# A change to a kernel

A Trainium2 kernel in raw Bass. Each change is traced through the code before it is run; then its result is given, and at the end why.

## The kernel

This version passes the check below. Parts that the changes do not touch are left out, as marked.

~~~python
import math
from contextlib import ExitStack
import concourse.bass as bass
from concourse import mybir
from concourse.bass import ds
F32 = mybir.dt.float32
F16 = mybir.dt.float16
BF16 = mybir.dt.bfloat16
I32 = mybir.dt.int32
U32 = mybir.dt.uint32
ALU = mybir.AluOpType
ACT = mybir.ActivationFunctionType
AX = mybir.AxisListType
PHASES = ("ffn", "attn0", "ffn", "moe", "attn1", "moe")
def macaron_block(nc: bass.Bass, ins, out, phases):
    tokens = ins["L0_attn_tokens"]
    NB, SEQ, D = tokens.shape
    P = 128
    TOK = NB * SEQ
    NT = TOK // P
    TPB = SEQ // P
    CH = 512
    NCH = TOK // CH
    TPC = CH // P
    INNER = ins["L0_attn_Wq"].shape[1]
    HEADS = ins["L0_attn_Wg"].shape[1]
    DH = INNER // HEADS
    PAIRS = HEADS // 2
    ITEMS = NB * PAIRS
    DFF = ins["L0_ffn_W1"].shape[0]
    FB = DFF // P
    EXPERTS, _, H = ins["L1_ffn_W1"].shape
    HB = H // P
    TOPK = 2
    ETILES = (TOPK * TOK + EXPERTS * (P - 1)) // P
    W_UP = 64.0
    LN_EPS = 1e-5
    RMS_EPS = 2.0 ** -23
    Q_UP = W_UP * DH ** -0.5
    EXP_LIFT = 4.0
    NEG = -1e30
    assert (P, CH, 2 * DH, TPC, TPB, HB) == (128, 512, 128, 4, 4, 4) and D == P
    ctx = ExitStack()
    with ctx:
        def sb(name, shape, dt):
            return ctx.enter_context(nc.sbuf_tensor(name, shape, dt))
        def sem(name):
            return ctx.enter_context(nc.semaphore(name))
        X = sb("X", [P, NT, D], F32)
        XN = sb("XN", [P, NT, D], F32)
        XTh = sb("XTh", [P, TOK], F16)
        XTl = sb("XTl", [P, TOK], F16)
        T32 = sb("T32", [P, CH], F32)
        ident = sb("ident", [P, P], F32)
        identh = sb("identh", [P, P], F16)
        identb = sb("identb", [P, P], BF16)
        mask_qk = sb("mask_qk", [P, P], BF16)
        mask_kq = sb("mask_kq", [P, P], BF16)
        ones32 = sb("ones32", [P, P], F32)
        onesh = sb("onesh", [P, P], F16)
        sel = sb("sel", [P, P], F16)
        before = sb("before", [P, P], F16)
        neghalf = sb("neghalf", [P, NT], F32)
        bst = sb("bst", [P, NT, 6], F32)
        mv = sb("mv", [P, NT, 2], F32)
        rstd = sb("rstd", [P, NT], F32)
        pw = sb("pw", [P, 4, NT], F32)
        b1c = sb("b1c", [P, FB], F32)
        b2h = sb("b2h", [P, D], F32)
        bout = sb("bout", [P, D], F32)
        normw = sb("normw", [P, 1], F32)
        gamma = sb("gamma", [P, 1], F32)
        beta = sb("beta", [P, 1], F32)
        bgate = sb("bgate", [P, EXPERTS], F32)
        F1 = sb("F1", [P, FB, P], F16)
        F2 = sb("F2", [P, FB, D], F16)
        fsm = sb("fsm", [P, 2, 4], F32)
        WQh = sb("WQh", [P, INNER], F16)
        WQl = sb("WQl", [P, INNER], F16)
        WKh = sb("WKh", [P, INNER], F16)
        WKl = sb("WKl", [P, INNER], F16)
        WVh = sb("WVh", [P, INNER], F16)
        WVl = sb("WVl", [P, INNER], F16)
        WOh = sb("WOh", [P, PAIRS, D], F16)
        WOl = sb("WOl", [P, PAIRS, D], F16)
        WGh = sb("WGh", [P, HEADS], F16)
# ... lines 87 to 101 left out
        ARENA = 19712
        arena = sb("arena", [P, ARENA], F32)
        used = [0]
        def carve(shape, dt):
            size = math.prod(shape)
            words = size if dt in (F32, I32, U32) else size // 2
            at = used[0]
            used[0] += words
            assert used[0] <= ARENA, used[0]
            v = arena[:, at:at + words]
            if dt != F32:
                v = v.bitcast(dt)
            names = "abcdef"[:len(shape)]
            if len(shape) > 1:
                v = v.rearrange(f"p ({' '.join(names)}) -> p {' '.join(names)}",
                                **{c: s for c, s in zip(names, shape)})
            return v
        h32 = carve([2, CH], F32)
        HH = carve([2, FB, CH], F16)
        HL = carve([2, FB, CH], F16)
        used[0] = 0
        RING = 4
        QKh = carve([RING, 2, CH], F16)
        QKl = carve([RING, 2, CH], F16)
        VH = carve([RING, TPB, 2, DH + 2], F16)
        VL = carve([RING, TPB, 2, DH], F16)
        PCOLS = 1280
        P32 = carve([2, PCOLS], F32)
        PH = carve([2, 2, PCOLS], F16)
        PL = carve([2, 2, PCOLS], F16)
        NM = carve([2, CH], F16)
        MX = carve([TPB, 2, DH], F16)
        O32 = carve([TPB, 2, DH], F32)
        OTh = carve([CH], F16)
        OTl = carve([CH], F16)
        osc = carve([2, 2, TPB], F32)
        used[0] = 0
        XSs = carve([NT, TOPK, 2, D], F16)
        XSt = carve([ETILES, 2 * D], F16)
        Gy = XSs.rearrange("p a b c d -> p (a b c d)").bitcast(F32)
        used[0] = NT * TOPK * D + ETILES * D
        logits = carve([NT, EXPERTS], F32)
        top8 = carve([NT, 8], F32)
        idx8 = carve([NT, 8], U32)
        idxf = carve([TOPK, NT], F32)
        hot = carve([TOPK, NT, EXPERTS], F32)
        hoth = carve([NT, EXPERTS], F16)
        prod = carve([TOPK, NT, EXPERTS], F32)
        wts = carve([4, NT], F32)
        posf = carve([TOPK, NT], F32)
        posi = carve([TOPK, NT], I32)
        cnt_i = carve([2, EXPERTS], I32)
        cnt = carve([4, EXPERTS], F32)
        cum = carve([EXPERTS, EXPERTS], F32)
        tile_e8 = carve([ETILES, EXPERTS], F32)
        tile_e = carve([2, 64], F32)
        tile_ei = carve([64], I32)
        XTt = carve([2, 2, P], F16)
        SA = carve([2, H], F32)
        G32 = carve([2, H], F32)
        GH = carve([2, HB, P], F16)
        GL = carve([2, HB, P], F16)
        YS = carve([2, D], F32)
        ps = ctx.enter_context(nc.psum_tensor("ps", [P, 8, CH], F32))
        x_sorted = nc.dram_tensor("x_sorted", (ETILES * P, 2 * D), F16).ap()
        y_sorted = nc.dram_tensor("y_sorted", (ETILES * P, D), F32).ap()
# ... lines 168 to 207 left out
        s_mx_ps = sem("mx_ps")
        s_mx_red = sem("mx_red")
        s_nm_ps = sem("nm_ps")
        s_nm_sb = sem("nm_sb")
# ... lines 212 to 242 left out
        def stored(m, parity):
            return m * ((ETILES + 1 - parity) // 2)
        def stepper(eng, chain):
            n = [0]
            def step(ins):
                n[0] += 1
                ins.then_inc(chain, 1)
                eng.wait_ge(chain, n[0])
            return step
# ... lines 252 to 280 left out
        NPIECE = len(pieces)
        def stage_as(i):
            src, cols = pieces[i][0], pieces[i][1]
            s = stage[:, i % 2, 0:cols]
            if len(src.shape) == 3:
                return s.rearrange("p (a b) -> p a b", a=src.shape[1])
            if len(src.shape) == 4:
                return s.rearrange("p (a b c) -> p a b c", a=src.shape[1], b=src.shape[2])
            return s
        LAGS = (0, 1, 2, 3, 4)
        def items(t):
            return tuple(t - lag if 0 <= t - lag < ITEMS else None for lag in LAGS)
        def seq_of(j):
            return j // PAIRS
        def run_items(body):
            for t in range(ITEMS + LAGS[-1]):
                body(t)
        MAX_UNITS = (((3, 0),), ((2, 0), (0, 3 * P)), ((1, 0),))
        EXP_UNITS = (((0, 0),), ((1, 0), (3, 3 * P)), ((2, 0),))
        UNIT_AT = (0, CH, 2 * CH)
        UNIT_W = (CH, CH, 2 * P)
        KEY_AT = {k: UNIT_AT[u] + at for u, unit in enumerate(EXP_UNITS) for k, at in unit}
        def run_tiles(eng, m, stages):
            def turn(t, par):
                for k, f in enumerate(stages):
                    if f is None:
                        continue
                    if isinstance(t, int):
                        if 0 <= t - k < ETILES:
                            f(t - k, (t - k) % 2, ETILES * m + t - k)
                    else:
                        f(t - k if k else t, (par - k) % 2, t + (ETILES * m - k))
# ... lines 313 to 321 left out
        def second_weights(i):
            bank = ps[:, 4 + i % 2, :]
            if i < 6:
                h_, l_, up = ((WQh, WQl, Q_UP), (WKh, WKl, W_UP), (WVh, WVl, W_UP))[i // 2]
                c = CH * (i % 2)
                return h_[:, c:c + CH], l_[:, c:c + CH], bank, up
            c = 4 * (i - 6)
            return WOh[:, c:c + 4], WOl[:, c:c + 4], bank.rearrange("p (c n) -> p c n", c=4), W_UP
        block = ctx.enter_context(nc.Block())
        @block.sync
        def _(sp):
# ... lines 333 to 348 left out
            for ph, n in plan:
# ... lines 350 to 356 left out
                if ph == "moe":
                    m = n["moe"]
                    sp.wait_ge(s_xs_sent, 16 * TOPK * NT * (m + 1))
                    sp.wait_ge(s_zero_in, 16)
                    sp.dma_start(XSt, x_sorted.rearrange("(t p) d -> p t d", p=P)).then_inc(s_xs_in, 16)
                    base = ETILES * m
                    with sp.Fori(0, ETILES // 2) as i:
                        for k in range(2):
                            sp.wait_ge(s_y_sb, i * 2 + (base + k + 1))
                            sp.dma_start(y_sorted[ds(i * (2 * P) + k * P, P), :], YS[:, k, :]).then_inc(s_y_out[k], 16)
                    for t in range(ETILES // 2 * 2, ETILES):
                        sp.wait_ge(s_y_sb, base + t + 1)
                        sp.dma_start(y_sorted[t * P:(t + 1) * P, :], YS[:, t % 2, :]).then_inc(s_y_out[t % 2], 16)
            sp.wait_ge(s_x_done, len(plan))
            sp.dma_start(out.rearrange("b (t p) d -> p (b t) d", p=P), X[:]).then_inc(s_out_done, 16)
            sp.wait_ge(s_out_done, 16)
        @block.gpsimd
        def _(pool):
            g = nc.gpsimd
            step = stepper(pool, s_pool_step)
            g.memset(ones32[:], 1.0)
            g.memset(onesh[:], 1.0)
            step(g.memset(sel[:], 0.0))
            step(g.memset(sel[0:1], 1.0))
            step(g.memset(sel[DH:DH + 1], 1.0))
            g.memset(neghalf[:], -0.5)
            g.memset(mask_qk[:], 0.0)
            step(g.memset(mask_kq[:], 0.0))
            g.affine_select(out=ident[:], in_=ones32[:], pattern=[[-1, P]], compare_op=ALU.is_equal, fill=0.0,
                            base=0, channel_multiplier=1)
            g.affine_select(out=before[:], in_=onesh[:], pattern=[[1, P]], compare_op=ALU.is_gt, fill=0.0,
                            base=0, channel_multiplier=-1)
            g.affine_select(out=mask_qk[:], in_=mask_qk[:], pattern=[[-1, P]], compare_op=ALU.is_ge, fill=NEG,
                            base=0, channel_multiplier=1)
            step(g.affine_select(out=mask_kq[:], in_=mask_kq[:], pattern=[[1, P]], compare_op=ALU.is_ge, fill=NEG,
                                 base=0, channel_multiplier=-1))
            g.tensor_copy(identh[:], ident[:])
            g.iota(iota_e[:], pattern=[[0, NT], [1, EXPERTS]], base=0, channel_multiplier=0,
                   allow_small_or_imprecise_dtypes=True)
            g.iota(iota_t[:], pattern=[[1, ETILES], [0, EXPERTS]], base=0, channel_multiplier=0,
                   allow_small_or_imprecise_dtypes=True)
            step(g.memset(upto[:], 1.0))
            g.affine_select(out=upto[:], in_=upto[:], pattern=[[1, EXPERTS], [-1, EXPERTS]], compare_op=ALU.is_ge,
                            fill=0.0, base=0, channel_multiplier=0)
            step(g.tensor_copy(identb[:], ident[:]))
            pool.wait_ge(s_small_in, 16 * 7)
            step(g.tensor_scalar(b2h[:], b2h[:], 0.5, None, ALU.mult))
            g.tensor_scalar(small[:, 4:5], b2h[:, 0:1], 0.0, None, ALU.mult).then_inc(s_const_pool, 1)
            if "moe" in phases:
                zeros = XTh[:, 0:2 * D]
                step(g.memset(zeros, 0.0))
                g.dma_start(x_sorted.rearrange("(t p) d -> p t d", p=P),
                            zeros.unsqueeze(1).broadcast_to([P, ETILES, 2 * D])).then_inc(s_zero_in, 16)
                pool.wait_ge(s_zero_in, 16)
            def norm(n, twice_normed):
                pool.wait_ge(s_ln_mv, n + 1)
                var = mv[:, :, 1]
                step(g.tensor_scalar(pw[:, 0, :], var, LN_EPS, None, ALU.add))
                if twice_normed is None:
                    g.tensor_tensor(rstd[:], pw[:, 0, :], neghalf[:], ALU.pow).then_inc(s_ln_rstd, 1)
                    return
                step(g.tensor_tensor(pw[:, 1, :], pw[:, 0, :], neghalf[:], ALU.pow))
                step(g.tensor_tensor(pw[:, 2, :], pw[:, 1, :], pw[:, 1, :], ALU.mult))
                step(g.tensor_tensor(pw[:, 3, :], pw[:, 2, :], var, ALU.mult))
                step(g.tensor_scalar(pw[:, 3, :], pw[:, 3, :], twice_normed, None, ALU.add))
                step(g.tensor_tensor(pw[:, 2, :], pw[:, 3, :], neghalf[:], ALU.pow))
                g.tensor_tensor(rstd[:], pw[:, 1, :], pw[:, 2, :], ALU.mult).then_inc(s_ln_rstd, 1)
            based = [0]
            def add_to_x(row, n):
                pool.wait_ge(s_ln_xn, NCH * (n + 1))
                g.tensor_tensor(X[:], X[:], row.unsqueeze(1).broadcast_to([P, NT, D]), ALU.add
                                ).then_inc(s_x_based, 1)
                based[0] += 1
                pool.wait_ge(s_x_based, based[0])
            def ffn(n, f):
                add_to_x(b2h[:], n)
                for u in range(NCH * FB):
                    c = u // FB
                    pool.wait_ge(s_h_relu, NCH * FB * f + u + 1)
                    if c >= 2:
                        pool.wait_ge(s_dn_ps, NCH * f + c - 1)
                    g.tensor_copy(HH[:, c % 2, u % FB, :], h32[:, u % 2, :]).then_inc(s_h_hi, 1)
            def attention(n, a, second):
# ... lines 440 to 442 left out
                base = a * ITEMS
                g.memset(MX, 0.0)
                g.memset(VH, 1.0).then_inc(s_att_set, 1)
                def body(t):
# ... lines 447 to 489 left out
        def _(act):
            a_ = nc.scalar
            for i, (src, cols, view, hi, lo, up) in enumerate(pieces):
                act.wait_ge(s_w_in[i % 2], 16 * (i // 2 + 1))
                a_.activation(hi, view(stage[:, i % 2, 0:cols]), ACT.Copy, scale=up).then_inc(s_w_hi, 1)
            def norm(n, mode):
                for c in range(NCH):
                    act.wait_ge(s_ln_tp, NCH * n + c + 1)
                    o = XTh[:, c * CH:(c + 1) * CH]
                    if mode == "plain":
                        ins_ = a_.activation(o, ps[:, c % 2, :], ACT.Copy)
                    elif mode == "scaled":
                        ins_ = a_.activation(o, ps[:, c % 2, :], ACT.Copy, scale=normw[:])
                    else:
                        ins_ = a_.activation(o, ps[:, c % 2, :], ACT.Identity, scale=gamma[:], bias=beta[:])
                    ins_.then_inc(s_ln_hi, 1)
            def ffn(n, f):
                for u in range(NCH * FB):
                    act.wait_ge(s_up_ps, NCH * FB * f + u + 1)
                    if u >= 2:
                        act.wait_ge(s_h_lo, NCH * FB * f + u - 1)
                    a_.activation(h32[:, u % 2, :], ps[:, 2 + u % 2, :], ACT.Relu,
                                  bias=b1c[:, u % FB:u % FB + 1]).then_inc(s_h_relu, 1)
            def attention(n, a, second):
# ... lines 514 to 524 left out
                def body(t):
                    p, m, s, v, o = items(t)
                    def exps(u):
                        j = base + s
                        act.wait_ge(s_st_ps, 3 * j + u + 1)
                        if s >= 1:
                            act.wait_ge(s_pl, 3 * j - 3 + u + 1)
                        a_.activation(P32[:, :, UNIT_AT[u]:UNIT_AT[u] + UNIT_W[u]], ps[:, 4:6, 0:UNIT_W[u]], ACT.Exp
                                      ).then_inc(s_ex_p, 1)
                    def p_high():
                        j = base + s
                        act.wait_ge(s_ex_p, 3 * j + 1)
                        if s >= 2:
                            act.wait_ge(s_av_ps, j - 1)
                        a_.activation(PH[:, s & 1, :, 0:CH], P32[:, :, 0:CH], ACT.Copy).then_inc(s_ph_act, 1)
                    def qk_high():
                        j = base + p
                        act.wait_ge(s_qk_ps, j + 1)
                        if p >= RING:
                            act.wait_ge(s_st_ps, 3 * (j - RING) + 3)
                        a_.activation(QKh[:, p % RING], ps[:, 0:2, :], ACT.Copy, scale=1.0 / W_UP).then_inc(s_qk_hi, 1)
                    def turned_high():
                        j = base + o
                        act.wait_ge(s_ot_ps, j + 1)
                        if o >= 1:
                            act.wait_ge(s_op_ps, j)
                        a_.activation(OTh, ps[:, 7, :], ACT.Copy).then_inc(s_oth_sb, 1)
                    def v_high():
                        j = base + p
                        act.wait_ge(s_v_ps, j + 1)
                        if p >= RING:
                            act.wait_ge(s_av_ps, j - RING + 1)
                        a_.activation(VH[:, p % RING, :, :, 0:DH],
                                      ps[:, 0, :].rearrange("p (a b c) -> p a b c", a=TPB, b=2), ACT.Copy,
                                      scale=1.0 / W_UP).then_inc(s_v_hi, 1)
                    def minus_max():
                        j = base + m
                        act.wait_ge(s_nm_ps, j + 1)
                        if m >= 2:
                            act.wait_ge(s_st_ps, 3 * (j - 2) + 3)
                        a_.activation(NM[:, m & 1], ps[:, 2, 0:CH // 2].bitcast(F16), ACT.Copy, scale=-1.0,
                                      bias=EXP_LIFT).then_inc(s_nm_sb, 1)
                    if s is not None:
# ... lines 568 to 585 left out
                def transposed(t, k, w):
                    act.wait_ge(s_t_ps, w + 1)
                    if not isinstance(t, int) or t >= 2:
                        act.wait_ge(s_ab_ps, w - 1)
                    a_.activation(XTt[:, k], ps[:, 0, 0:2 * P].rearrange("p (a b) -> p a b", a=2), ACT.Copy
                                  ).then_inc(s_t_sb, 1)
                def gate(t, k, w):
                    act.wait_ge(s_ab_ps, w + 1)
                    if not isinstance(t, int) or t >= 2:
                        act.wait_ge(s_g32_rdy, w - 1)
                    a_.activation(SA[:, k, :], ps[:, 1 + k, :], ACT.Silu, scale=1.0 / W_UP).then_inc(s_a_sb, 1)
# ... lines 597 to 606 left out
        def _(dve):
            v_ = nc.vector
            step = stepper(dve, s_dve_step)
            if "ffn" in phases:
                dve.wait_ge(s_f_in, 32)
                for k in range(2):
                    v_.tensor_reduce(fsm[:, k, 0:1], XN[:, FB * k:FB * (k + 1), :], AX.XY, ALU.add,
                                     apply_absolute_value=True).then_inc(s_f_abs, 1)
                dve.wait_ge(s_f_sum, 1)
                for k in range(2):
                    step(v_.tensor_scalar(fsm[:, k, 1:2], ps[:, 0, k:k + 1], 1.0 / (DFF * D), 1e-5, ALU.mult, ALU.add))
                    step(v_.tensor_scalar(fsm[:, k, 2:3], fsm[:, k, 1:2], 0.5, None, ALU.mult))
                    step(v_.tensor_scalar(fsm[:, k, 3:4], fsm[:, k, 1:2], -0.5, None, ALU.mult))
# ... lines 620 to 622 left out
                    v_.scalar_tensor_tensor(w, w, fsm[:, k, 2:3], low, ALU.is_gt, ALU.subtract
                                            ).then_inc(s_f_tern, 1)
                for k, dst in enumerate((F1, F2)):
                    dve.wait_ge(s_f_tp, k + 1)
                    v_.tensor_copy(dst[:].rearrange("p a b -> p (a b)"), ps[:, 1 + k, :]).then_inc(s_f_got, 1)
            for i, (src, cols, view, hi, lo, up) in enumerate(pieces):
                dve.wait_ge(s_w_hi, i + 1)
                v_.scalar_tensor_tensor(lo, view(stage[:, i % 2, 0:cols]), up, hi, ALU.mult, ALU.subtract
                                        ).then_inc(s_w_lo, 1)
            def norm(n, mode):
# ... lines 633 to 648 left out
                for c in range(NCH):
                    dve.wait_ge(s_ln_hi, NCH * n + c + 1)
                    h = XTh[:, c * CH:(c + 1) * CH]
                    l = XTl[:, c * CH:(c + 1) * CH]
                    src = ps[:, c % 2, :]
                    if mode == "plain":
# ... lines 655 to 657 left out
                    else:
                        if c:
                            dve.wait_ge(s_ln_lo, NCH * n + c)
                        step(v_.tensor_scalar(T32[:], src, gamma[:], beta[:], ALU.mult, ALU.add))
                        ins_ = v_.tensor_tensor(l, T32[:], h, ALU.subtract)
                    ins_.then_inc(s_ln_lo, 1)
            def ffn(n, f, np_):
                def x_add(c):
                    dve.wait_ge(s_dn_ps, NCH * f + c + 1)
                    xs = X[:, TPC * c:TPC * (c + 1), :]
                    ins_ = v_.scalar_tensor_tensor(xs, ps[:, 4 + c % 2, :].rearrange("p (t d) -> p t d", t=TPC), 0.5,
                                                   xs, ALU.mult, ALU.add)
                    ins_.then_inc(s_x_att, 1)
                dve.wait_ge(s_x_based, np_)
                for u in range(NCH * FB):
                    c = u // FB
                    dve.wait_ge(s_h_hi, NCH * FB * f + u + 1)
                    v_.tensor_tensor(HL[:, c % 2, u % FB, :], h32[:, u % 2, :], HH[:, c % 2, u % FB, :], ALU.subtract
                                     ).then_inc(s_h_lo, 1)
                    if u % FB == 1 and c >= 1:
                        x_add(c - 1)
                x_add(NCH - 1)
            def attention(n, a, second, xa, np_, fb):
                base = a * ITEMS
                if second:
                    dve.wait_ge(s_x_based, np_)
                    for i in range(8):
                        dve.wait_ge(s_w_hi, NPIECE + i + 1)
                        hi, lo, src, up = second_weights(i)
                        v_.scalar_tensor_tensor(lo, src, up, hi, ALU.mult, ALU.subtract).then_inc(s_w_lo, 1)
                else:
                    dve.wait_ge(s_g_exp, 1)
                    step(v_.tensor_scalar(gates[:], gates[:], 1.0, None, ALU.add))
                dve.wait_ge(s_att_set, a + 1)
                def body(t):
                    p, m, s, v, o = items(t)
                    def maxima(u):
                        j = base + m
                        dve.wait_ge(s_mx_ps, 3 * j + u + 1)
                        if u == 0 and m >= 1:
                            dve.wait_ge(s_nm_ps, j)
                        for i, at in MAX_UNITS[u]:
                            ins_ = v_.tensor_reduce(MX[:, i, :, 0], ps[:, 2:4, at:at + P * (i + 1)], AX.X, ALU.max)
                        ins_.then_inc(s_mx_red, 1)
                    def qk_low():
                        j, r = base + p, p % RING
                        dve.wait_ge(s_qk_hi, j + 1)
                        v_.scalar_tensor_tensor(QKl[:, r], ps[:, 0:2, :], 1.0 / W_UP, QKh[:, r], ALU.mult, ALU.subtract
                                                ).then_inc(s_qk_lo, 1)
                    def turned_low():
                        dve.wait_ge(s_oth_sb, base + o + 1)
                        v_.tensor_tensor(OTl, ps[:, 7, :], OTh, ALU.subtract).then_inc(s_otl_sb, 1)
                    def v_low():
                        r = p % RING
                        dve.wait_ge(s_v_hi, base + p + 1)
                        v_.scalar_tensor_tensor(VL[:, r].rearrange("p a b c -> p (a b) c"),
                                                ps[:, 0, :].rearrange("p (a c) -> p a c", a=2 * TPB), 1.0 / W_UP,
                                                VH[:, r].rearrange("p a b c -> p (a b) c")[:, :, 0:DH],
                                                ALU.mult, ALU.subtract
                                                ).then_inc(s_v_lo, 1)
                    def evacuate():
                        j = base + v
                        dve.wait_ge(s_av_ps, j + 1)
                        o4 = ps[:, 6:8, 0:TPB * (DH + 1)].rearrange("p x (a b) -> p x a b", a=TPB)
                        den = o4[:, :, :, DH]
                        if not second:
                            q = seq_of(v) * TPB
                            h = (v % PAIRS) * 2
                            v_.tensor_tensor(osc[:, 0], den, gates[:, q:q + TPB, h:h + 2].rearrange("p a x -> p x a"),
                                             ALU.mult).then_inc(s_o_f, 1)
                            dve.wait_ge(s_o_f, fb + 2 * v + 1)
                            den = osc[:, 0]
                        v_.reciprocal(osc[:, 1], den).then_inc(s_o_f, 1)
# ... lines 731 to 736 left out
                    def add_out():
                        dve.wait_ge(s_op_ps, base + o + 1)
                        dve.wait_ge(s_x_att, xa + o)
                        q = seq_of(o) * TPB
                        xs = X[:, q:q + TPB, :]
                        v_.scalar_tensor_tensor(xs, ps[:, 1, :].rearrange("p (t d) -> p t d", t=TPB), 1.0 / W_UP, xs,
                                                ALU.mult, ALU.add).then_inc(s_x_att, 1)
                    if m is not None:
                        maxima(0)
# ... lines 746 to 759 left out
            def moe(n, m):
                dve.wait_ge(s_r_ps, m + 1)
                step(v_.tensor_scalar(logits, ps[:, 2, 0:NT * EXPERTS].rearrange("p (t e) -> p t e", t=NT), 1.0 / W_UP,
                                      None, ALU.mult))
                step(v_.tensor_tensor(logits, logits, bgate[:].unsqueeze(1).broadcast_to([P, NT, EXPERTS]), ALU.add))
                for t in range(NT):
                    ins_ = v_.max(top8[:, t, :], logits[:, t, :])
                step(ins_)
                for t in range(NT):
# ... lines 769 to 777 left out
                step(ins_)
                v_.tensor_tensor(hoth, hot[:, 0], hot[:, 1], ALU.add).then_inc(s_r_hot, 1)
                dve.wait_ge(s_r_exp, 2 * m + 2)
                step(v_.tensor_scalar(wts[:, 0, :], wts[:, 1, :], 1.0, None, ALU.add))
                step(v_.reciprocal(wts[:, 2, :], wts[:, 0, :]))
                step(v_.tensor_tensor(wts[:, 3, :], wts[:, 1, :], wts[:, 2, :], ALU.mult))
                dve.wait_ge(s_r_rank, m + 1)
                step(v_.tensor_scalar(cnt[:, 0, :], ps[:, 4, 0:EXPERTS], float(P - 1), None, ALU.add))
                step(v_.tensor_copy(cnt_i[:, 0, :], cnt[:, 0, :]))
                step(v_.tensor_scalar(cnt_i[:, 1, :], cnt_i[:, 0, :], int(math.log2(P)), None, ALU.logical_shift_right))
                step(v_.tensor_copy(cnt[:, 1, :], cnt_i[:, 1, :]))
                step(v_.tensor_tensor(cum, upto[:], cnt[:, 1, :].unsqueeze(1).broadcast_to([P, EXPERTS, EXPERTS]),
                                      ALU.mult))
                step(v_.tensor_reduce(cnt[:, 2, :], cum, AX.X, ALU.add))
                step(v_.tensor_tensor(cnt[:, 3, :], cnt[:, 2, :], cnt[:, 1, :], ALU.subtract))
                step(v_.tensor_scalar(cnt[:, 3, :], cnt[:, 3, :], float(P), None, ALU.mult))
                step(v_.tensor_tensor(prod[:, 0], ps[:, 3, 0:NT * EXPERTS].rearrange("p (t e) -> p t e", t=NT),
                                      cnt[:, 3, :].unsqueeze(1).broadcast_to([P, NT, EXPERTS]), ALU.add))
                step(v_.tensor_tensor(prod[:, 1], prod[:, 0], hot[:, 1], ALU.mult))
                step(v_.tensor_tensor(prod[:, 0], prod[:, 0], hot[:, 0], ALU.mult))
                step(v_.tensor_reduce(posf, prod, AX.X, ALU.add))
                v_.tensor_copy(posi, posf).then_inc(s_r_pos, 1)
                step(v_.tensor_tensor(tile_e8, iota_t[:], cnt[:, 2, :].unsqueeze(1).broadcast_to([P, ETILES, EXPERTS]),
                                      ALU.is_ge))
                step(v_.tensor_reduce(tile_e[:, 0, 0:ETILES], tile_e8, AX.X, ALU.add))
                step(v_.tensor_scalar(tile_e[:, 1, 0:ETILES], tile_e[:, 0, 0:ETILES], float(EXPERTS - 1), None, ALU.min))
                step(v_.tensor_copy(tile_ei[:, 0:ETILES], tile_e[:, 1, 0:ETILES]))
# ... lines 805 to 826 left out
                def result(t, k, w):
                    dve.wait_ge(s_y_ps, w + 1)
                    if not isinstance(t, int) or t >= 2:
                        dve.wait_ge(s_y_out[k], (t >> 1) * 16 + 16 * stored(m, k))
                    v_.tensor_scalar(YS[:, k, :], ps[:, 5 + k, 0:D], 0.5 / W_UP, None, ALU.mult).then_inc(s_y_sb, 1)
                run_tiles(dve, m, (None, product, result))
                dve.wait_ge(s_xs_sent, 16 * TOPK * NT * (m + 1))
                for t in range(NT):
                    x1 = X[:, t, :]
                    step(v_.scalar_tensor_tensor(x1, XN[:, t, :], 0.5, x1, ALU.mult, ALU.add))
                for t in range(NT):
                    for j in range(TOPK):
                        if j == 0 and t % 4 == 0:
                            dve.wait_ge(s_y_got[t // 4], 16 * TOPK * 4 * (m + 1))
                        at = (t * TOPK + j) * D
                        step(v_.tensor_tensor(X[:, t, :], X[:, t, :], Gy[:, at:at + D], ALU.add))
            xa = np_ = fb = 0
            for i, (ph, n) in enumerate(plan):
                norm(n["norm"], {"attn0": "scaled", "attn1": "affine"}.get(ph, "plain"))
                if ph == "ffn":
# ... lines 847 to 859 left out
        def _(pe):
            mm = nc.tensor.matmul
            pe.wait_ge(s_const_pool, 1)
            if "ffn" in phases:
                pe.wait_ge(s_f_abs, 2)
                for k in range(2):
                    ins_ = mm(ps[:, 0, k:k + 1], ones32[:], fsm[:, k, 0:1], start=True, stop=True)
                ins_.then_inc(s_f_sum, 1)
                for k in range(2):
# ... lines 869 to 873 left out
            def norm(n):
                for c in range(NCH):
                    pe.wait_ge(s_ln_xn, NCH * n + c + 1)
                    if c >= 2:
                        pe.wait_ge(s_ln_lo, NCH * n + c - 1)
                    for i in range(TPC):
                        ins_ = nc.tensor.transpose(ps[:, c % 2, i * P:(i + 1) * P], XN[:, TPC * c + i, :], ident[:])
                    ins_.then_inc(s_ln_tp, 1)
            def split_mm(dst, sh, sl, mh, ml, inc=None):
                mm(dst, sh, mh, start=True, stop=False)
                mm(dst, sh, ml, start=False, stop=False)
                ins_ = mm(dst, sl, mh, start=False, stop=True)
                if inc is not None:
                    ins_.then_inc(inc, 1)
                return ins_
            def ffn(n, f):
                def down(c):
                    pe.wait_ge(s_h_lo, NCH * FB * f + FB * (c + 1))
                    for i in range(TPC):
                        for k in range(FB):
                            for part in (HH, HL):
                                ins_ = mm(ps[:, 4 + c % 2, i * D:(i + 1) * D], part[:, c % 2, k, i * P:(i + 1) * P],
                                          F2[:, k, :], start=(k == 0 and part is HH), stop=(k == FB - 1 and part is HL))
                    ins_.then_inc(s_dn_ps, 1)
                for c in range(NCH):
                    pe.wait_ge(s_ln_lo, NCH * n + c + 1)
                    for k in range(FB):
                        u = FB * c + k
                        if u >= 2:
                            pe.wait_ge(s_h_relu, NCH * FB * f + u - 1)
                        mm(ps[:, 2 + u % 2, :], F1[:, k, :], XTh[:, c * CH:(c + 1) * CH], start=True, stop=False)
                        mm(ps[:, 2 + u % 2, :], F1[:, k, :], XTl[:, c * CH:(c + 1) * CH], start=False, stop=True
                           ).then_inc(s_up_ps, 1)
                    if c >= 1:
                        down(c - 1)
                down(NCH - 1)
            def attention(n, a, second, xa):
# ... lines 911 to 938 left out
                    pe.wait_ge(s_g_exp, 1)
                pe.wait_ge(s_att_set, a + 1)
                def body(t):
                    p, m, s, v, o = items(t)
                    def project_qk():
                        j = base + p
                        if p >= 1:
                            pe.wait_ge(s_v_lo, j)
                        if p >= LAGS[-1] + 1:
                            pe.wait_ge(s_x_att, xa + p - LAGS[-1])
                        hp = slice((p % PAIRS) * P, (p % PAIRS + 1) * P)
                        seq = slice(seq_of(p) * SEQ, (seq_of(p) + 1) * SEQ)
                        split_mm(ps[:, 0, :], WQh[:, hp], WQl[:, hp], XTh[:, seq], XTl[:, seq])
                        split_mm(ps[:, 1, :], WKh[:, hp], WKl[:, hp], XTh[:, seq], XTl[:, seq], s_qk_ps)
                    def project_v():
                        pe.wait_ge(s_qk_lo, base + p + 1)
                        hp = slice((p % PAIRS) * P, (p % PAIRS + 1) * P)
                        for i in range(TPB):
                            k = seq_of(p) * SEQ + i * P
                            tok = slice(k, k + P)
                            split_mm(ps[:, 0, i * P:(i + 1) * P], XTh[:, tok], XTl[:, tok], WVh[:, hp], WVl[:, hp],
                                     s_v_ps if i == TPB - 1 else None)
                    def maxima(u):
                        j, r = base + m, m % RING
                        if u == 0:
                            pe.wait_ge(s_qk_hi, j + 1)
                            if m >= 1:
                                pe.wait_ge(s_nm_sb, j)
                        else:
                            pe.wait_ge(s_mx_red, 3 * j + u)
                        for n_, (i, at) in enumerate(MAX_UNITS[u]):
                            for x in range(2):
                                rows = slice(x * DH, (x + 1) * DH)
                                mm(ps[:, 2 + x, at:at + (i + 1) * P], QKh[rows, r, 0, i * P:(i + 1) * P],
                                   QKh[rows, r, 1, 0:(i + 1) * P], start=(n_ == 0), stop=False)
                    def max_masks(u):
                        for n_, (i, at) in enumerate(MAX_UNITS[u]):
                            for x in range(2):
                                ins_ = mm(ps[:, 2 + x, at + i * P:at + (i + 1) * P], identb[:], mask_qk[:],
                                          start=False, stop=(n_ == len(MAX_UNITS[u]) - 1))
                        ins_.then_inc(s_mx_ps, 1)
                    def max_rows():
                        pe.wait_ge(s_mx_red, 3 * (base + m) + 3)
                        for i in range(TPB):
                            ins_ = nc.tensor.transpose(ps[:, 2, i * P // 2:(i + 1) * P // 2].bitcast(F16),
                                                       MX[:, i].rearrange("p x d -> p (x d)"), identh[:])
                        ins_.then_inc(s_nm_ps, 1)
                    def scores(u):
                        j, r = base + s, s % RING
                        if u == 0:
                            pe.wait_ge(s_nm_sb, j + 1)
                            pe.wait_ge(s_qk_lo, j + 1)
                        if u or s >= 1:
                            pe.wait_ge(s_ex_p, 3 * j + u)
                        for n_, (k, at) in enumerate(EXP_UNITS[u]):
                            w = SEQ - k * P
                            blk = slice(k * P, (k + 1) * P)
                            for part in range(4):
                                for x in range(2):
                                    rows = slice(x * DH, (x + 1) * DH)
                                    if part == 3:
                                        keys, queries = sel[rows], NM[rows, s & 1, k * P:SEQ]
                                    else:
                                        keys = (QKl if part == 1 else QKh)[rows, r, 1, blk]
                                        queries = (QKl if part == 2 else QKh)[rows, r, 0, k * P:SEQ]
                                    mm(ps[:, 4 + x, at:at + w], keys, queries, start=(n_ == 0 and part == 0),
                                       stop=False)
                    def score_masks(u):
                        for n_, (k, at) in enumerate(EXP_UNITS[u]):
                            for x in range(2):
                                ins_ = mm(ps[:, 4 + x, at:at + P], identb[:], mask_kq[:], start=False,
                                          stop=(n_ == len(EXP_UNITS[u]) - 1))
                        ins_.then_inc(s_st_ps, 1)
                    def outputs(x):
                        j, r, b = base + v, v % RING, v & 1
                        if x == 0:
                            pe.wait_ge(s_pl, 3 * j + 3)
                            if v >= 1:
                                pe.wait_ge(s_o_ev, j)
                        elif v >= 1:
                            pe.wait_ge(s_otl_sb, j)
                        for i in range(TPB):
                            c = i * (DH + 1)
                            for k in range(i + 1):
                                at = KEY_AT[k] + (i - k) * P
                                ph_, pl_ = PH[:, b, x, at:at + P], PL[:, b, x, at:at + P]
                                mm(ps[:, 6 + x, c:c + DH + 1], ph_, VH[:, r, k, x, 0:DH + 1], start=(k == 0), stop=False)
                                mm(ps[:, 6 + x, c:c + DH], ph_, VL[:, r, k, x, :], start=False, stop=False)
                                ins_ = mm(ps[:, 6 + x, c:c + DH + 1], pl_, VH[:, r, k, x, 0:DH + 1], start=False,
                                          stop=(k == i))
                        if x == 1:
                            ins_.then_inc(s_av_ps, 1)
                    def turn_outputs():
                        pe.wait_ge(s_o_ev, base + o + 1)
                        for i in range(TPB):
                            ins_ = nc.tensor.transpose(ps[:, 7, i * P:(i + 1) * P],
                                                       O32[:, i].rearrange("p x d -> p (x d)"), ident[:])
                        ins_.then_inc(s_ot_ps, 1)
                    def project_out():
                        pe.wait_ge(s_otl_sb, base + o + 1)
                        if p is not None:
                            pe.wait_ge(s_qk_lo, base + p + 1)
                        elif o >= 1:
                            pe.wait_ge(s_x_att, xa + o)
                        for i in range(TPB):
                            blk = slice(i * P, (i + 1) * P)
                            split_mm(ps[:, 1, i * D:(i + 1) * D], OTh[:, blk], OTl[:, blk],
                                     WOh[:, o % PAIRS], WOl[:, o % PAIRS], s_op_ps if i == TPB - 1 else None)
                    if s is not None:
                        scores(0)
                    if m is not None:
                        maxima(0)
                    if s is not None:
                        score_masks(0)
                    if m is not None:
                        max_masks(0)
                    if p is not None:
                        project_qk()
                    if o is not None:
                        turn_outputs()
                    if s is not None:
                        scores(1)
                    if m is not None:
                        maxima(1)
                    if s is not None:
                        score_masks(1)
                    if m is not None:
                        max_masks(1)
                    if p is not None:
                        project_v()
                    if s is not None:
                        scores(2)
                    if m is not None:
                        maxima(2)
                    if s is not None:
                        score_masks(2)
                    if m is not None:
                        max_masks(2)
                    if v is not None:
                        outputs(0)
                    if m is not None:
                        max_rows()
                    if v is not None:
                        outputs(1)
                    if o is not None:
                        project_out()
                run_items(body)
            def moe(n, m):
                pe.wait_ge(s_ln_lo, NCH * (n + 1))
                pe.wait_ge(s_w_lo, NPIECE)
                for t in range(NT):
                    tok = slice(t * P, (t + 1) * P)
                    split_mm(ps[:, 2, t * EXPERTS:(t + 1) * EXPERTS], XTh[:, tok], XTl[:, tok], RGh[:], RGl[:],
                             s_r_ps if t == NT - 1 else None)
                pe.wait_ge(s_r_hot, 2 * m + 1)
                mm(ps[:, 3, 0:NT * EXPERTS], before[:], hoth.rearrange("p t e -> p (t e)"), start=True, stop=False)
                for t in range(NT - 1):
                    mm(ps[:, 3, (t + 1) * EXPERTS:NT * EXPERTS].rearrange("p (t e) -> p t e", e=EXPERTS), onesh[:],
                       hoth[:, t, :].unsqueeze(1).broadcast_to([P, NT - 1 - t, EXPERTS]), start=False,
                       stop=(t == NT - 2))
                for t in range(NT):
                    ins_ = mm(ps[:, 4, 0:EXPERTS], onesh[:], hoth[:, t, :], start=(t == 0), stop=(t == NT - 1))
                ins_.then_inc(s_r_rank, 1)
                pe.wait_ge(s_r_hot, 2 * m + 2)
                pe.wait_ge(s_xs_in, 16 * (m + 1))
                def turned(t, k, w):
                    if not isinstance(t, int) or t >= 1:
                        pe.wait_ge(s_t_sb, w)
                    for part in range(2):
                        src = XSt.rearrange("p t d -> p (t d)")[:, ds(t * (2 * D) + part * D, D)]
                        ins_ = mm(ps[:, 0, part * P:(part + 1) * P], src, identh[:], start=True, stop=True)
                    ins_.then_inc(s_t_ps, 1)
                def expert(t):
                    return pe.value_load(tile_ei[0:1, ds(t, 1)], min_val=0, max_val=EXPERTS - 1)
                def up(t, k, w):
                    e = expert(t)
                    pe.wait_ge(s_t_sb, w + 1)
                    if not isinstance(t, int) or t >= 2:
                        pe.wait_ge(s_g32_rdy, w - 1)
                    for bank, wh, wl in ((1 + k, E1h, E1l), (3 + k, E3h, E3l)):
                        for f in range(HB):
                            whf = wh[:].rearrange("p e h -> p (e h)")[:, ds(e * H + f * P, P)]
                            wlf = wl[:].rearrange("p e h -> p (e h)")[:, ds(e * H + f * P, P)]
                            ins_ = split_mm(ps[:, bank, f * P:(f + 1) * P], whf, wlf, XTt[:, k, 0, :], XTt[:, k, 1, :])
                    ins_.then_inc(s_ab_ps, 1)
                def down(t, k, w):
# ... lines 1125 to 1128 left out
                    for f in range(HB):
                        wh = E2h[:].rearrange("p e c d -> p (e c d)")[:, ds(e * (HB * D) + f * D, D)]
                        wl = E2l[:].rearrange("p e c d -> p (e c d)")[:, ds(e * (HB * D) + f * D, D)]
                        dst = ps[:, 5 + k, 0:D]
                        mm(dst, GH[:, k, f, :], wh, start=(f == 0), stop=False)
                        mm(dst, GH[:, k, f, :], wl, start=False, stop=False)
                        ins_ = mm(dst, GL[:, k, f, :], wh, start=False, stop=(f == HB - 1))
                    ins_.then_inc(s_y_ps, 1)
                run_tiles(pe, m, (turned, up, down))
# ... lines 1138 to 1148 left out
def kernel(**inputs):
# ... lines 1150 to 1152 left out
    from concourse.bass_utils import run_bass_kernel_spmd as _run
    nc = _bacc.Bacc("TRN2", target_bir_lowering=False, num_devices=1)
    arrays, args = {}, {}
    for name, a in inputs.items():
        a = _np.ascontiguousarray(a)
        arrays[f"in_{name}"] = a
        args[name] = nc.dram_tensor(f"in_{name}", a.shape, _mybir.dt.from_np(a.dtype), kind="ExternalInput").ap()
    shape = inputs["L0_attn_tokens"].shape
    out = nc.dram_tensor("out_x", shape, _mybir.dt.float32, kind="ExternalOutput").ap()
# ... lines 1162 to 1164 left out
~~~

## The check

Each version is built for the chip and then run in the instruction-level simulator with its race detector on. The run must end, and the outputs must be finite and agree with the reference within bounds. A version can fail by a data race, a semaphore race, a deadlock, NaN or inf, wrong values, a read of memory that it has not written, or a refusal by the build. The simulator fills memory that was never written with NaN and refuses most reads of bytes that still belong to an earlier tile.

## Change 1, to the kernel above

~~~diff
--- before.py
+++ after.py
@@ -54,7 +54,7 @@
         ident = sb("ident", [P, P], F32)
         identh = sb("identh", [P, P], F16)
         identb = sb("identb", [P, P], BF16)
-        mask_qk = sb("mask_qk", [P, P], BF16)
+        mask_qk = sb("mask_qk", [P, CH], F32)
         mask_kq = sb("mask_kq", [P, P], BF16)
         ones32 = sb("ones32", [P, P], F32)
         onesh = sb("onesh", [P, P], F16)
@@ -135,6 +135,8 @@
         OTh = carve([CH], F16)
         OTl = carve([CH], F16)
         osc = carve([2, 2, TPB], F32)
+        masked = carve([2, CH], F32)
+        MX_DONE = (0, 2, 6, 8)
         used[0] = 0
         XSs = carve([NT, TOPK, 2, D], F16)
         XSt = carve([ETILES, 2 * D], F16)
@@ -386,8 +388,8 @@
                             base=0, channel_multiplier=1)
             g.affine_select(out=before[:], in_=onesh[:], pattern=[[1, P]], compare_op=ALU.is_gt, fill=0.0,
                             base=0, channel_multiplier=-1)
-            g.affine_select(out=mask_qk[:], in_=mask_qk[:], pattern=[[-1, P]], compare_op=ALU.is_ge, fill=NEG,
-                            base=0, channel_multiplier=1)
+            g.affine_select(out=mask_qk[:, CH - P:CH], in_=mask_qk[:, CH - P:CH], pattern=[[-1, P]],
+                            compare_op=ALU.is_ge, fill=NEG, base=0, channel_multiplier=1)
             step(g.affine_select(out=mask_kq[:], in_=mask_kq[:], pattern=[[1, P]], compare_op=ALU.is_ge, fill=NEG,
                                  base=0, channel_multiplier=-1))
             g.tensor_copy(identh[:], ident[:])
@@ -696,9 +698,16 @@
                         dve.wait_ge(s_mx_ps, 3 * j + u + 1)
                         if u == 0 and m >= 1:
                             dve.wait_ge(s_nm_ps, j)
+                        n_ = 8 * j + MX_DONE[u]
                         for i, at in MAX_UNITS[u]:
-                            ins_ = v_.tensor_reduce(MX[:, i, :, 0], ps[:, 2:4, at:at + P * (i + 1)], AX.X, ALU.max)
-                        ins_.then_inc(s_mx_red, 1)
+                            w = P * (i + 1)
+                            for x in range(2):
+                                n_ += 1
+                                if n_ >= 3:
+                                    dve.wait_ge(s_mx_red, n_ - 2)
+                                v_.tensor_tensor_reduce(masked[:, x, 0:w], ps[:, 2 + x, at:at + w],
+                                                        mask_qk[:, CH - w:CH], 1.0, NEG, ALU.add, ALU.max,
+                                                        accum_out=MX[:, i, x, 0:1]).then_inc(s_mx_red, 1)
                     def qk_low():
                         j, r = base + p, p % RING
                         dve.wait_ge(s_qk_hi, j + 1)
@@ -965,20 +974,16 @@
                             if m >= 1:
                                 pe.wait_ge(s_nm_sb, j)
                         else:
-                            pe.wait_ge(s_mx_red, 3 * j + u)
+                            pe.wait_ge(s_mx_red, 8 * j + MX_DONE[u])
                         for n_, (i, at) in enumerate(MAX_UNITS[u]):
                             for x in range(2):
                                 rows = slice(x * DH, (x + 1) * DH)
-                                mm(ps[:, 2 + x, at:at + (i + 1) * P], QKh[rows, r, 0, i * P:(i + 1) * P],
-                                   QKh[rows, r, 1, 0:(i + 1) * P], start=(n_ == 0), stop=False)
-                    def max_masks(u):
-                        for n_, (i, at) in enumerate(MAX_UNITS[u]):
-                            for x in range(2):
-                                ins_ = mm(ps[:, 2 + x, at + i * P:at + (i + 1) * P], identb[:], mask_qk[:],
-                                          start=False, stop=(n_ == len(MAX_UNITS[u]) - 1))
+                                ins_ = mm(ps[:, 2 + x, at:at + (i + 1) * P], QKh[rows, r, 0, i * P:(i + 1) * P],
+                                          QKh[rows, r, 1, 0:(i + 1) * P], start=(n_ == 0),
+                                          stop=(n_ == len(MAX_UNITS[u]) - 1))
                         ins_.then_inc(s_mx_ps, 1)
                     def max_rows():
-                        pe.wait_ge(s_mx_red, 3 * (base + m) + 3)
+                        pe.wait_ge(s_mx_red, 8 * (base + m) + 8)
                         for i in range(TPB):
                             ins_ = nc.tensor.transpose(ps[:, 2, i * P // 2:(i + 1) * P // 2].bitcast(F16),
                                                        MX[:, i].rearrange("p x d -> p (x d)"), identh[:])
@@ -1050,8 +1055,6 @@
                         maxima(0)
                     if s is not None:
                         score_masks(0)
-                    if m is not None:
-                        max_masks(0)
                     if p is not None:
                         project_qk()
                     if o is not None:
@@ -1062,8 +1065,6 @@
                         maxima(1)
                     if s is not None:
                         score_masks(1)
-                    if m is not None:
-                        max_masks(1)
                     if p is not None:
                         project_v()
                     if s is not None:
@@ -1072,8 +1073,6 @@
                         maxima(2)
                     if s is not None:
                         score_masks(2)
-                    if m is not None:
-                        max_masks(2)
                     if v is not None:
                         outputs(0)
                     if m is not None:
~~~

### Trace

1. The diff, in order.
 - `mask_qk` changes from [P, P] BF16 to [P, CH] F32.
 - The arena gains `masked = carve([2, CH], F32)` after `osc`, and `MX_DONE = (0, 2, 6, 8)` is defined.
 - Pool's `affine_select` now works on `mask_qk[:, CH - P:CH]`.
 - DVE `maxima`: the `tensor_reduce` over banks 2 and 3 becomes one `tensor_tensor_reduce` per (i, x), each incrementing `s_mx_red`, with a wait on `n_ - 2`.
 - PE `maxima`: the wait becomes `8 * j + MX_DONE[u]`, `stop` moves to the score matmul, and `s_mx_ps` is incremented there. `max_masks` goes.
 - PE `max_rows` waits for `8 * (base + m) + 8`.
 - The three calls to `max_masks` go.

2. Arena space, in 4-byte words with DH = 64. QKh 2048, QKl 2048, VH 1056, VL 1024, P32 2560, PH 2560, PL 2560, NM 512, MX 256, O32 512, OTh 256, OTl 256 and osc 16 make 15664. Adding `masked` (1024) gives 16688, below 19712. `mask_qk` grows by 1792 bytes per partition. The full SBUF sum cannot be formed with the allocation lines left out, and the growth is small.

3. Who else holds words 15664 to 16688? The ffn buffers end at 1024 + 2048 + 2048 = 5120 with FB = 4. The moe buffers may or may not reach there, since NT and EXPERTS are not printed. If they do, attention after moe follows the X update, which waits for `s_y_got`, and those gathers come after the expert tiles' results. Moe after attention starts from the norm of X, which needs every item's outputs and so every maximum. The definition of `stage` is not printed, but its DVE reads all precede the phases in DVE order and each followed the ACT read through `s_w_hi`. No concurrent user is visible.

4. Mask contents. `g.memset(mask_qk[:], 0.0)` now covers all 512 columns, and the following `step(g.memset(mask_kq...))` waits before the select. The select keeps the value where p - c >= 0 and fills NEG elsewhere, in columns 384:512. For i = 3, w = 512 and the slice is 0:512, so the triangle lies on keys 384:512. For i = 2, w = 384 and the slice is 128:512, so the triangle lies on keys 256:384. For i = 0, w = 128 and the slice is exactly the triangle. Each diagonal block is masked and the rest gets 0.

5. Does DVE see the mask finished? It never waits on `s_const_pool` in the printed lines. It does wait on `s_att_set`, incremented by Pool after the whole constant section with its steps, and on `s_mx_ps`, incremented by PE after `pe.wait_ge(s_const_pool, 1)`. The select is followed by the stepped select of `mask_kq`. Either path orders the read.

6. Semaphore counts. MAX_UNITS has 1, 2 and 1 entries, hence 2, 4 and 2 DVE operations over x, totals 2, 6 and 8. For j = 0: u = 0 gives n_ = 1, 2; u = 1 starts from 2 and gives 3 to 6; u = 2 gives 7, 8. For j = 1 the start is 8, giving 9 to 16. For the last item of an attention, j = base + ITEMS - 1, the end is 8(j + 1), and the next attention's base continues there. PE waits for 8j + 2 before unit 1, 8j + 6 before unit 2, and 8j + 8 before `max_rows`. These match. DVE alone increments, so no alternative increment can meet a wait.

7. Overwriting `masked`. Operation n writes half x = (n - 1) mod 2. The previous writer of that half is n - 2, and `dve.wait_ge(s_mx_red, n_ - 2)` stands in front for n >= 3. Operation 9 waits for 7, both x = 0. Nothing reads `masked`. The accumulators go to distinct MX[:, i, x, 0] cells within an item. The next item's first write is behind `dve.wait_ge(s_nm_ps, j)`, after PE's transposes.

8. PSUM reuse. Unit 1 overwrites banks 2 and 3 after both readers of unit 0 are complete (count 2). Unit 2 waits for all four readers of unit 1. `max_rows` writes bank 2 after count 8. The next item's unit 0 waits for `s_nm_sb` at j, after ACT read bank 2; bank 3's reads lie behind the same chain. No bank conflict appears.

9. Accumulation flags. In unit 1, n_ = 0 writes columns 0:384 with start=True, and n_ = 1 writes 384:512 with start=False into cleared bits, hence an overwrite. Units 0 and 2 have one entry, so start and stop are both True; unit 2 writes 0:256 and reads only 0:256. The matmul that writes unit 1's columns 0:384 has stop=False. Does that matter? The Trainium skill says `last_mm` has no observable effect on hardware and that hardware allows a synchronised read in mid-group, so on the chip the data is right.

10. Does the increment on the last x = 1 matmul cover the x = 0 one? They sit in different row tiles (partitions 0:64 and 64:128), and the full-row mask matmul that used to follow is gone. The Trainium skill's TensorE page states that matmuls, even packed in tiles, complete in program order and that one increment on the last is sound. Within a group the x = 0 tile writes only bank 2 and x = 1 only bank 3, so no two row tiles share a bank concurrently here. The mark therefore covers both.

11. The removed block held no wait, only the increment, which moved. PE reaches `score_masks` with the same conditions. DVE's new waits concern its own earlier operations, so no cycle arises.

12. Operand legality. in0 is PSUM fp32, in1 is SBUF fp32: one PSUM tensor input, as the vector rules require, and one SBUF input, so the two-quadrant hazard cannot arise. The output is SBUF, shape [128, w] on all three. The accumulator is fp16 [128, 1], and a max into fp16 sums nothing, so a low-precision accumulation objection has little ground. By its arguments the operation is add, scale 1.0, then max seeded with NEG. Every row has at least its own diagonal key, so the result is a finite score.

13. Values. The maximum covers the same unmasked keys as before and is rounded to fp16 as before. MX columns other than 0 stay zero from Pool's memset.

14. Weighing: every count, bank and mask slice closes. The riskiest new access is the reused `masked` half together with the immediate PSUM reuse; `dve.wait_ge(s_mx_red, n_ - 2)` and PE's `8 * j + MX_DONE[u]` close them. What remains is whether the builder accepts the new instruction form and whether unseen lines still use the old counts. The forecast is a pass.

Verdict before the run: it passes the check (chance of passing: 84 in 100).

### Result

The version passed the check. It also gave the right result on a Trainium2 chip.

## Why change 1 passed

A near version failed with a data race:

~~~text
RaceCondition: Single-core race (core 0)
WRITE(arena) without proper synchronization with prior op WRITE(arena) which is DVE instruction #155, but this WRITE is only synchronized with DVE instructions through #153.
Prior Instruction I-3460 : DVE TENSOR_TENSOR_REDUCE_ADD_MAX wait:S[mx_ps]>=1 out=[dt.float32@arena_set+15664:[[19712, 128], [1, 512]], dt.float16@arena_set+29120:[[39424, 128], [1, 1]]] in=[dt.float32@ps_set+1024:[[4096, 128], [1, 512]], dt.float32@mask_qk_set:[[512, 128], [1, 512]], -1000000000000000000000000000000, 1] isa_opcode=174 verify=True op_name=TENSOR_TENSOR_REDUCE_ADD_MAX rd1_en=True subdim=0 shape=CustomDveShape.TTSS imm2=0.0 row=1 perf_max=0 stateful=False 
[cut]
~~~

From that version to this one (the hunks that bear on the fault; 2 others are left out):

~~~diff
--- before.py
+++ after.py
@@ -136,5 +136,6 @@
         OTl = carve([CH], F16)
         osc = carve([2, 2, TPB], F32)
-        masked = carve([CH], F32)
+        masked = carve([2, CH], F32)
+        MX_DONE = (0, 2, 6, 8)
         used[0] = 0
         XSs = carve([NT, TOPK, 2, D], F16)
@@ -698,11 +699,14 @@
                         if u == 0 and m >= 1:
                             dve.wait_ge(s_nm_ps, j)
+                        n_ = 8 * j + MX_DONE[u]
                         for i, at in MAX_UNITS[u]:
                             w = P * (i + 1)
                             for x in range(2):
-                                ins_ = v_.tensor_tensor_reduce(masked[:, 0:w], ps[:, 2 + x, at:at + w],
-                                                               mask_qk[:, CH - w:CH], 1.0, NEG, ALU.add, ALU.max,
-                                                               accum_out=MX[:, i, x, 0:1])
-                        ins_.then_inc(s_mx_red, 1)
+                                n_ += 1
+                                if n_ >= 3:
+                                    dve.wait_ge(s_mx_red, n_ - 2)
+                                v_.tensor_tensor_reduce(masked[:, x, 0:w], ps[:, 2 + x, at:at + w],
+                                                        mask_qk[:, CH - w:CH], 1.0, NEG, ALU.add, ALU.max,
+                                                        accum_out=MX[:, i, x, 0:1]).then_inc(s_mx_red, 1)
                     def qk_low():
                         j, r = base + p, p % RING
~~~

The weakest place is the scratch output `masked`: DVE writes it in every `tensor_tensor_reduce`, and nothing reads it.

In the near version it was one buffer, `carve([CH])`. Both x passes wrote `masked[:, 0:w]` with no wait between them, and only the last operation of a unit incremented `s_mx_red`. The message names the prior write: DVE #155, 512 fp32 words at arena word 15664, with its accumulator at fp16 offset 29120, which is `MX[:, 3, 0, 0:1]`. That is the first unit with x = 0. The later write is likely the x = 1 operation on the same words. It was synchronized only through #153.

The rule comes from the message: the checker wants two overlapping DVE writes properly synchronized (a wait or an explicit drain), and issue order on the same queue does not count. The Trainium skill calls the queue strict FIFO, yet measures a same-engine read-after-write as unsafe without a wait. For two writes it gives no measurement.

In the passing version `masked[:, x, 0:w]` alternates two halves, every operation increments `s_mx_red`, and `dve.wait_ge(s_mx_red, n_ - 2)` stands before operation n. Operation 3 reuses the half of operation 1 and waits for count 1; operation 9 waits for 7. Operations 1 and 2 use different halves and need no wait.

The trace in hindsight. The forecast was right. Step 7 decided it: each half of `masked` is rewritten two operations later, behind a wait for exactly that count. Step 2's offset of 15664 words is confirmed by the message. Step 14's doubt, whether the builder accepts the new instruction, is settled by the run, and so is step 12's on the fp16 accumulator output. Step 3 rested on left-out lines for `stage` and on unprinted sizes for the moe buffers; the pass shows no conflict there.

To carry over. When an instruction gains a scratch output that nobody reads, check that output for write-after-write between consecutive operations on the same engine. Confirm that the semaphore wait before each reuse reaches the last writer of that same slot.
